# A change to a kernel

A Trainium2 kernel in raw Bass. Each change is traced through the code before it is run; then its result is given, and at the end why.

## The inputs

From the reference program:

~~~python
kernel_name = 'mk_prb_d1_jaxref_r8_e2b032'
_drawn_inputs = setup_inputs
def setup_inputs(seed: int=0):
    np.random.seed(seed)
    _w = jnp.asarray
    def _L0_attn_setup():
        import jax, jax.numpy as jnp
        import numpy as np
        B, S, E, H, D = (4, 256, 128, 16, 64)
        def _large_negative_number(dtype):
            return jnp.asarray(-0.7 * jnp.finfo(dtype).max, dtype=dtype)
        key = jax.random.key(seed)
        k1, k2, k3 = jax.random.split(key, 3)
        x = jax.random.normal(k1, (B, S, E), dtype=jnp.float32)
        qkv_w = jax.random.normal(k2, (E, H, 3 * D), dtype=jnp.float32) * (1.0 / np.sqrt(E))
        qkv_b = jnp.zeros((H, 3 * D), dtype=jnp.float32)
        out_w = jax.random.normal(k3, (H, D, E), dtype=jnp.float32) * (1.0 / np.sqrt(H * D))
        out_b = jnp.zeros((E,), dtype=jnp.float32)
        return {'x': x, 'qkv_w': qkv_w, 'qkv_b': qkv_b, 'out_w': out_w, 'out_b': out_b}
    _L0_attn_in = _L0_attn_setup()
    def _L0_ffn_setup():
        import jax, jax.numpy as jnp
        import numpy as np
        DIM = 128
        def _reference_tuple_inner(x, W_r, W_k, W_v, mu_r, mu_k):
            B, T, C = x.shape
            x_prev = jnp.concatenate([jnp.zeros((B, 1, C), x.dtype), x[:, :-1, :]], axis=1)
            xr = mu_r * x + (1.0 - mu_r) * x_prev
            xk = mu_k * x + (1.0 - mu_k) * x_prev
            r = jax.nn.sigmoid(jnp.einsum('btc,dc->btd', xr, W_r))
            k = jnp.einsum('btc,dc->btd', xk, W_k)
            k_act = jnp.square(jax.nn.relu(k))
            out = r * jnp.einsum('btc,dc->btd', k_act, W_v)
            new_state = x[:, -1, :]
            return (out, new_state)
        key = jax.random.key(seed)
        ks = jax.random.split(key, 6)
        B, T, C = (8, 256, DIM)
        x = jax.random.normal(ks[0], (B, T, C), dtype=jnp.float32)
        s = 1.0 / np.sqrt(C)
        W_r = jax.random.uniform(ks[1], (C, C), jnp.float32, -s, s)
        W_k = jax.random.uniform(ks[2], (C, C), jnp.float32, -s, s)
        W_v = jax.random.uniform(ks[3], (C, C), jnp.float32, -s, s)
        mu_r = jax.random.uniform(ks[4], (C,), jnp.float32)
        mu_k = jax.random.uniform(ks[5], (C,), jnp.float32)
        return {'x': x, 'W_r': W_r, 'W_k': W_k, 'W_v': W_v, 'mu_r': mu_r, 'mu_k': mu_k}
    _L0_ffn_in = _L0_ffn_setup()
    _d = {'L0_attn_x': _L0_attn_in['x'], 'L0_attn_qkv_w': _L0_attn_in['qkv_w'], 'L0_attn_qkv_b': _L0_attn_in['qkv_b'], 'L0_attn_out_w': _L0_attn_in['out_w'], 'L0_attn_out_b': _L0_attn_in['out_b'], 'L0_ffn_W_r': _L0_ffn_in['W_r'], 'L0_ffn_W_k': _L0_ffn_in['W_k'], 'L0_ffn_W_v': _L0_ffn_in['W_v'], 'L0_ffn_mu_r': _L0_ffn_in['mu_r'], 'L0_ffn_mu_k': _L0_ffn_in['mu_k']}
    _x0 = _d['L0_attn_x']
    _d['L0_attn_x'] = jax.random.normal(jax.random.fold_in(jax.random.key(seed), 1), (16, 256, 128), dtype=_x0.dtype)
    del _x0
    return _d
def setup_inputs(seed=0):
    import zlib
    import numpy as np
    out = dict(_drawn_inputs(seed))
    spreads = {'L0_attn_qkv_b': (0.0, 0.1), 'L0_attn_out_b': (0.0, 0.1)}
    factors = {'L0_ffn_W_r': 3.264, 'L0_ffn_mu_r': 6.42}
    for name, (base, spread) in spreads.items():
        noise = np.random.default_rng([zlib.crc32(name.encode()), seed]).standard_normal(out[name].shape)
        drawn = base * np.exp(spread * noise) if base else spread * noise
        out[name] = jnp.asarray(drawn.astype(out[name].dtype))
    for name, factor in factors.items():
        out[name] = (out[name] * factor).astype(out[name].dtype)
    return out
~~~

## The kernel

This version passes the check below.

~~~python
from contextlib import ExitStack
import concourse.bass as bass
from concourse import mybir
ALU = mybir.AluOpType
ACT = mybir.ActivationFunctionType
F32 = mybir.dt.float32
F32R = mybir.dt.float32r
P = 128
BATCHES, TOKENS, E = 16, 256, 128
HEADS, D = 16, 64
PAIRS = HEADS // 2
QB = TOKENS // P
CAUSAL = P + TOKENS
EPS = 1e-5
MASKED = -0.7 * 3.4028234663852886e38
HIGHEST = 3.4e38
STEPS = 4
GROUP = HEADS // STEPS
GROUP_COLS = GROUP * D
PAIRS_PER = GROUP // 2
START, LAST = -4, 2 * STEPS - 1
JOBS = ((("qk", 2), ("qk", 3), ("v", 0), ("v", 1)),
        (("qk", 4), ("qk", 5), ("v", 2), ("mix_rk",)),
        (("qk", 6), ("qk", 7), ("v", 3), ("xT",)),
        (("qk", 0), ("qk", 1), ("mix_v",)))
AHEAD = {(2, "xT"), (3, "qk")}
KINDS = ("mix_rk", "mix_v", "qk", "v", "xT")
DVE_HEADS = (0, 2, 3)
ACT_HEADS = (1,)
DVE_NORMS = (0, 2)
POOL_NORMS = (1, 3)
HALVES = (slice(0, D), slice(D, P))
BLOCK_COLS = (slice(0, P), slice(P, CAUSAL))
CHUNKS = (slice(0, 4), slice(4, 8), slice(8, 16))
def chunk_of(head):
    return next(n for n, heads in enumerate(CHUNKS) if head < heads.stop)
class Step:
    def __init__(self, turn, c):
        self.turn, self.c = turn, c
        self.t = c % STEPS
    def back(self, n):
        return Step(self.turn, self.c - n)
    def number(self):
        return self.turn * STEPS + self.c if isinstance(self.turn, int) else None
    def batch(self, ahead=0):
        n = self.number()
        return n is None or 0 <= n // STEPS + ahead < BATCHES
    def count(self, per_batch, so_far):
        return self.turn * per_batch + (self.c // STEPS) * per_batch + so_far
    def heads(self, k):
        return self.count(HEADS, self.t * GROUP + k + 1)
    def groups(self):
        return self.count(STEPS, self.t + 1)
    def copies(self, k):
        of = DVE_HEADS if k in DVE_HEADS else ACT_HEADS
        return self.count(STEPS * len(of), self.t * len(of) + of.index(k) + 1)
    def norms(self, k):
        of = DVE_NORMS if k in DVE_NORMS else POOL_NORMS
        return self.count(STEPS * len(of), self.t * len(of) + of.index(k) + 1)
    def ahead(self, i):
        return int((self.t, JOBS[self.t][i][0]) in AHEAD)
    def has_job(self, i):
        return i < len(JOBS[self.t]) and self.batch(self.ahead(i))
    def job(self, i):
        kind, *what = JOBS[self.t][i]
        per, at = {"qk": PAIRS, "v": STEPS}.get(kind, 1), what[0] if what else 0
        return self.count(per, per * self.ahead(i) + at + 1)
    def job_before(self, i):
        if i >= 2:
            return self, i - 2
        s = self.back(1)
        return s, max(n for n in range(len(JOBS[s.t])) if n % 2 == i % 2)
def build(nc, x, xT, qkv_w, qkv_b, out_w, out_b, w_r, w_k, w_v, mu_r, mu_k, outT):
    with ExitStack() as ctx:
        def sb(name, shape, dt=F32):
            return ctx.enter_context(nc.sbuf_tensor(name, shape, dt))
        def bank(name):
            return ctx.enter_context(nc.psum_tensor(name, [P, 512], F32))
        def sem(name):
            return ctx.enter_context(nc.semaphore(name))
        wqkv = sb("wqkv", [E, HEADS, 3 * D])
        wq = [sb("wq_hi", [E, HEADS, D], F32R), sb("wq_lo", [E, HEADS, D], F32R)]
        wk = [sb("wk_hi", [E, HEADS, D], F32R), sb("wk_lo", [E, HEADS, D], F32R)]
        wv = [sb("wv_hi", [E, HEADS, D], F32R), sb("wv_lo", [E, HEADS, D], F32R)]
        bias = sb("bias", [P, 3, PAIRS])
        wo = sb("wo", [P, PAIRS, E])
        bo = sb("bo", [E, 1])
        bo_all = sb("bo_all", [E, 1])
        wr_sb, wk_sb, wv_sb = sb("mix_wr", [E, E]), sb("mix_wk", [E, E]), sb("mix_wv", [E, E])
        mu = sb("mu", [E, 2])
        ident = sb("ident", [P, P])
        mask = sb("mask", [P, CAUSAL])
        rsqrt_exp = sb("rsqrt_exp", [P, QB])
        eps = sb("eps", [P, QB])
        clear = sb("clear", [P, GROUP + 1])
        x_in = sb("x_in", [P, QB, E])
        stats = sb("stats", [P, QB, 6])
        mean_var = sb("mean_var", [P, QB, 2])
        var_eps = sb("var_eps", [P, QB])
        rstd = sb("rstd", [P, QB])
        centred = sb("centred", [P, QB, E])
        xn = sb("xn", [P, QB, E])
        xnT = sb("xnT", [E, 1 + TOKENS])
        xnT_hi, xnT_lo = sb("xnT_hi", [E, TOKENS], F32R), sb("xnT_lo", [E, TOKENS], F32R)
        qk = sb("qk", [P, PAIRS, 2 * TOKENS])
        v = sb("v", [P, QB, HEADS * D])
        x_res = sb("x_res", [E, TOKENS])
        x_step = sb("x_step", [E, TOKENS])
        x_mix = sb("x_mix", [E, 2, TOKENS])
        r_tanh = sb("r_tanh", [E, TOKENS])
        k_relu = sb("k_relu", [E, TOKENS])
        k_act = sb("k_act", [E, TOKENS])
        gated = sb("gated", [E, TOKENS])
        rest = sb("rest", [E, TOKENS])
        y = sb("y", [E, TOKENS])
        scores = sb("scores", [P, GROUP, CAUSAL])
        neg_top = sb("neg_top", [P, GROUP, QB])
        probs = sb("probs", [P, 2, GROUP, CAUSAL])
        total = sb("total", [P, GROUP, QB])
        inv_total = sb("inv_total", [P, GROUP, QB])
        probsT = sb("probsT", [P, 2, GROUP, CAUSAL])
        attnT = sb("attnT", [P, 2, PAIRS_PER, TOKENS])
        ps_head = [bank(f"ps_head{k}") for k in range(GROUP)]
        ps_attn = bank("ps_attn")
        ps_out = bank("ps_out")
        ps_side = [bank("ps_side0"), bank("ps_side1")]
        qkv_w_in = [sem(f"qkv_w_in{n}") for n in range(len(CHUNKS))]
        small_in = sem("small_in")
        weights_in = sem("weights_in")
        x_in_loaded = sem("x_in_loaded")
        x_res_loaded = sem("x_res_loaded")
        y_free = sem("y_free")
        mask_parts = sem("mask_parts")
        consts_ready = sem("consts_ready")
        hi_ready = sem("hi_ready")
        weights_split = sem("weights_split")
        v_bias_done = sem("v_bias_done")
        bo_done = sem("bo_done")
        stats_done = sem("stats_done")
        mean_done = sem("mean_done")
        var_done = sem("var_done")
        rstd_done = sem("rstd_done")
        centred_done = sem("centred_done")
        xn_done = sem("xn_done")
        xnT_done = sem("xnT_done")
        xnT_hi_done = sem("xnT_hi_done")
        xnT_split = sem("xnT_split")
        side_done = {k: sem(f"side_{k}_done") for k in KINDS}
        qk_ready = sem("qk_ready")
        v_ready = sem("v_ready")
        step_done = sem("step_done")
        mix_done = sem("mix_done")
        relu_done = sem("relu_done")
        k_act_done = sem("k_act_done")
        gated_done = sem("gated_done")
        residue_done = sem("residue_done")
        scores_done = sem("scores_done")
        masked_done = sem("masked_done")
        exp_done = sem("exp_done")
        inv_done = sem("inv_done")
        norm_dve = sem("norm_dve")
        norm_pool = sem("norm_pool")
        turned = sem("turned")
        probsT_dve = sem("probsT_dve")
        probsT_act = sem("probsT_act")
        pv_done = sem("pv_done")
        attnT_done = sem("attnT_done")
        out_done = sem("out_done")
        y_done = sem("y_done")
        side_free = {"xT": xnT_hi_done, "qk": qk_ready, "v": v_ready, "mix_rk": relu_done, "mix_v": gated_done}
        block = ctx.enter_context(nc.Block())
        SMALL_LOADS, WEIGHT_LOADS, CONSTS = 4, 4, 5
        def wait(eng, signal, n):
            if not isinstance(n, int) or n > 0:
                eng.wait_ge(signal, n)
        def copied(k):
            return probsT_dve if k in DVE_HEADS else probsT_act
        def run(eng, step_work):
            for c in range(START, STEPS):
                step_work(Step(0, c))
            with eng.Fori(1, BATCHES - 1) as turn:
                for c in range(STEPS):
                    step_work(Step(turn, c))
            for c in range(LAST + 1):
                step_work(Step(BATCHES - 1, c))
        def tokens(first):
            return slice(first, first + TOKENS) if isinstance(first, int) else bass.ds(first, TOKENS)
        def columns(s, ahead):
            return tokens((s.turn + (s.c // STEPS + ahead)) * TOKENS)
        def rows(s, ahead):
            first = s.turn * TOKENS + (s.c // STEPS + ahead) * TOKENS
            return x[tokens(first), :].rearrange("(b p) e -> p b e", p=P)
        @block.sync
        def _(sync):
            def load_weights():
                for n, heads in enumerate(CHUNKS):
                    sync.dma_start(wqkv[:, heads, :], qkv_w[:, heads, :]).then_inc(qkv_w_in[n], 16)
                sync.dma_start(wr_sb[:], w_r).then_inc(weights_in, 16)
                sync.dma_start(wk_sb[:], w_k).then_inc(weights_in, 16)
                sync.dma_start(wv_sb[:], w_v).then_inc(weights_in, 16)
                sync.dma_start(wo[:], out_w.rearrange("(c p) e -> p c e", p=P)).then_inc(weights_in, 16)
            def step_work(s):
                if s.t == 0 and s.batch(1):
                    wait(sync, xn_done, s.count(1, 1))
                    sync.dma_start(x_in[:], rows(s, 1)).then_inc(x_in_loaded, 16)
                if s.number() == START:
                    load_weights()
                if s.t == 3 and s.batch(-1):
                    wait(sync, y_done, s.count(1, 0))
                    sync.dma_start(outT[:, columns(s, -1)], y[:]).then_inc(y_free, 16)
                if s.t == 3 and s.batch():
                    sync.dma_start(x_res[:], xT[:, columns(s, 0)]).then_inc(x_res_loaded, 16)
            run(sync, step_work)
            sync.wait_ge(y_free, 16 * (BATCHES + 1))
        @block.gpsimd
        def _(pool):
            pool.memset(ident[:], 0.0).then_inc(mask_parts, 1)
            pool.memset(mask[:], 0.0).then_inc(mask_parts, 1)
            pool.memset(xnT[:, 0:1], 0.0).then_inc(mask_parts, 1)
            pool.memset(y[:], 0.0).then_inc(y_free, 16)
            pool.memset(rsqrt_exp[:], -0.5).then_inc(consts_ready, 1)
            pool.memset(eps[:], EPS).then_inc(consts_ready, 1)
            pool.wait_ge(mask_parts, 3)
            pool.affine_select(out=ident[:], in_=ident[:], compare_op=ALU.not_equal, fill=1.0, base=0,
                               pattern=[[-1, P]], channel_multiplier=1).then_inc(consts_ready, 1)
            for diagonal in (slice(0, P), slice(CAUSAL - P, CAUSAL)):
                pool.affine_select(out=mask[:, diagonal], in_=mask[:, diagonal], compare_op=ALU.is_ge,
                                   fill=MASKED, base=0, pattern=[[-1, P]],
                                   channel_multiplier=1).then_inc(consts_ready, 1)
            pool.wait_ge(consts_ready, CONSTS)
            def norm_head(s, k):
                if s.batch():
                    wait(pool, inv_done, s.heads(k))
                    for b, cols in enumerate(BLOCK_COLS):
                        block_probs = probs[:, s.t % 2, k, cols]
                        width = cols.stop - cols.start
                        last = pool.tensor_tensor(block_probs, block_probs,
                                                  inv_total[:, k, b:b + 1].to_broadcast([P, width]), ALU.mult)
                    last.then_inc(norm_pool, 1)
            def step_work(s):
                norm_head(s.back(1), 3)
                if s.t == 1 and s.batch(1):
                    wait(pool, mean_done, s.count(1, 2))
                    pool.tensor_tensor(var_eps[:], mean_var[:, :, 1], eps[:], ALU.add).then_inc(var_done, 1)
                    wait(pool, var_done, s.count(1, 2))
                    wait(pool, xn_done, s.count(1, 1))
                    pool.tensor_tensor(rstd[:], var_eps[:], rsqrt_exp[:], ALU.pow).then_inc(rstd_done, 1)
                    wait(pool, side_done["xT"], s.count(1, 1))
                    pool.tensor_tensor(centred[:], x_in[:], mean_var[:, :, 0:1].to_broadcast([P, QB, E]),
                                       ALU.subtract).then_inc(centred_done, 1)
                    wait(pool, rstd_done, s.count(1, 2))
                    wait(pool, centred_done, s.count(1, 2))
                    pool.tensor_tensor(xn[:], centred[:], rstd[:, :, None].to_broadcast([P, QB, E]),
                                       ALU.mult).then_inc(xn_done, 1)
                if s.t == 2 and s.batch():
                    wait(pool, relu_done, s.count(1, 1))
                    pool.tensor_tensor(k_act[:], k_relu[:], k_relu[:], ALU.mult).then_inc(k_act_done, 1)
                if s.t == 3 and s.batch(1):
                    wait(pool, xnT_done, s.count(1, 2))
                    wait(pool, mix_done, s.count(1, 1))
                    pool.tensor_tensor(x_step[:], xnT[:, 1:], xnT[:, 0:TOKENS],
                                       ALU.subtract).then_inc(step_done, 1)
                norm_head(s, 1)
            run(pool, step_work)
        @block.tensor
        def _(pe):
            pe.wait_ge(consts_ready, CONSTS)
            def split_product(out, weights, acts):
                parts = ((0, 0), (0, 1), (1, 0))
                for n, (a, b) in enumerate(parts):
                    mm = pe.matmul(out, weights[a], acts[b], start=(n == 0), stop=(n == len(parts) - 1))
                return mm
            def side_work(s, i):
                if not s.has_job(i):
                    return
                kind, *what = JOBS[s.t][i]
                out = ps_side[i % 2]
                last, n = s.job_before(i)
                if last.has_job(n):
                    wait(pe, side_free[JOBS[last.t][n][0]], last.job(n))
                if kind == "xT":
                    wait(pe, xn_done, s.job(i))
                    for b in range(QB):
                        mm = pe.transpose(out[:, b * P:(b + 1) * P], xn[:, b, :], ident[:])
                elif kind == "qk":
                    if s.number() is not None and s.number() < STEPS:
                        pe.wait_ge(weights_split, 3 * chunk_of(2 * what[0]) + 2)
                    wait(pe, xnT_split, s.count(1, 1 + s.ahead(i)))
                    pair = slice(2 * what[0], 2 * what[0] + 2)
                    acts = (xnT_hi[:], xnT_lo[:])
                    split_product(out[:, 0:TOKENS], [w[:, pair, :] for w in wq], acts)
                    mm = split_product(out[:, TOKENS:2 * TOKENS], [w[:, pair, :] for w in wk], acts)
                elif kind == "v":
                    group = what[0]
                    if s.number() is not None and s.number() < STEPS:
                        pe.wait_ge(weights_split, 3 * chunk_of((group + 1) * GROUP - 1) + 3)
                    wait(pe, xnT_split, s.count(1, 1))
                    heads = slice(group * GROUP, (group + 1) * GROUP)
                    for b in range(QB):
                        block_tokens = slice(b * P, (b + 1) * P)
                        mm = split_product(out[:, b * GROUP_COLS:(b + 1) * GROUP_COLS],
                                           (xnT_hi[:, block_tokens], xnT_lo[:, block_tokens]),
                                           [w[:, heads, :] for w in wv])
                elif kind == "mix_rk":
                    wait(pe, mix_done, s.count(1, 1))
                    if s.number() is not None and s.number() < STEPS:
                        pe.wait_ge(weights_in, 16 * WEIGHT_LOADS)
                    pe.matmul(out[:, 0:TOKENS], wr_sb[:], x_mix[:, 0, :], start=True, stop=True)
                    mm = pe.matmul(out[:, TOKENS:2 * TOKENS], wk_sb[:], x_mix[:, 1, :], start=True, stop=True)
                elif kind == "mix_v":
                    wait(pe, k_act_done, s.count(1, 1))
                    mm = pe.matmul(out[:, 0:TOKENS], wv_sb[:], k_act[:], start=True, stop=True)
                mm.then_inc(side_done[kind], 1)
            def score_pair(s, j):
                pair = PAIRS_PER * s.t + j
                wait(pe, qk_ready, s.count(PAIRS, pair + 1))
                before = s.back(2)
                for k in (2 * j, 2 * j + 1):
                    wait(pe, copied(k), before.copies(k))
                    if not before.batch():
                        wait(pe, masked_done, s.back(1).heads(k))
                for b, cols in ((1, BLOCK_COLS[1]), (0, BLOCK_COLS[0])):
                    for n, at in enumerate(HALVES):
                        mm = pe.matmul(ps_head[2 * j + n][:, cols], qk[at, pair, b * P:(b + 1) * P],
                                       qk[at, pair, TOKENS:TOKENS + (b + 1) * P], start=True, stop=True)
                mm.then_inc(scores_done, 1)
            def turn_head(s, k):
                u = s.back(1)
                if u.batch():
                    wait(pe, norm_dve if k in DVE_NORMS else norm_pool, u.norms(k))
                    if s.batch():
                        wait(pe, masked_done, s.heads(k))
                    else:
                        wait(pe, copied(k), s.back(2).copies(k))
                    for n in range(CAUSAL // P):
                        cols = slice(n * P, (n + 1) * P)
                        mm = pe.transpose(ps_head[k][:, cols], probs[:, u.t % 2, k, cols], ident[:])
                    mm.then_inc(turned, 1)
            def out_work(s):
                u = s.back(3)
                if u.batch():
                    wait(pe, attnT_done, u.groups())
                    if u.t == 0:
                        wait(pe, y_done, u.count(1, 0))
                        if u.number() == 0:
                            pe.wait_ge(bo_done, 1)
                    for j in range(PAIRS_PER):
                        mm = pe.matmul(ps_out[:, 0:TOKENS], wo[:, PAIRS_PER * u.t + j, :], attnT[:, u.t % 2, j, :],
                                       start=(u.t == 0 and j == 0), stop=(u.t == STEPS - 1 and j == PAIRS_PER - 1))
                    if u.t == STEPS - 1:
                        mm.then_inc(out_done, 1)
            def pv_work(s):
                u = s.back(2)
                if u.batch():
                    for k in (DVE_HEADS[-1], ACT_HEADS[-1]):
                        wait(pe, copied(k), u.copies(k))
                    wait(pe, v_ready, u.groups())
                    wait(pe, attnT_done, u.back(1).groups())
                    for j in range(PAIRS_PER):
                        first = j * TOKENS
                        for b, (queries, cols) in enumerate(((slice(first, first + TOKENS), slice(0, TOKENS)),
                                                             (slice(first + P, first + TOKENS), slice(TOKENS, CAUSAL)))):
                            for n, at in enumerate(HALVES):
                                h = GROUP * u.t + 2 * j + n
                                mm = pe.matmul(ps_attn[at, queries], v[:, b, h * D:(h + 1) * D],
                                               probsT[:, u.t % 2, 2 * j + n, cols], start=(b == 0), stop=(b == QB - 1))
                    mm.then_inc(pv_done, 1)
            def step_work(s):
                if s.batch():
                    for j in range(PAIRS_PER):
                        score_pair(s, j)
                side_work(s, 0)
                side_work(s, 1)
                turn_head(s, 0)
                turn_head(s, 1)
                side_work(s, 2)
                turn_head(s, 2)
                turn_head(s, 3)
                side_work(s, 3)
                if s.number() == 1:
                    pe.wait_ge(weights_in, 16 * WEIGHT_LOADS)
                    pe.wait_ge(small_in, 16 * SMALL_LOADS)
                    for p in range(PAIRS):
                        mm = pe.matmul(ps_out[:, 0:1], wo[:, p, :], bias[:, 2, p:p + 1],
                                       start=(p == 0), stop=(p == PAIRS - 1))
                    mm.then_inc(v_bias_done, 1)
                out_work(s)
                pv_work(s)
            run(pe, step_work)
        @block.scalar
        def _(act):
            act.dma_start(bias[:], qkv_b).then_inc(small_in, 16)
            act.dma_start(mu[:, 0:1], mu_r).then_inc(small_in, 16)
            act.dma_start(mu[:, 1:2], mu_k).then_inc(small_in, 16)
            act.dma_start(bo[:], out_b).then_inc(small_in, 16)
            def upper_weights(c):
                heads = CHUNKS[c]
                act.wait_ge(qkv_w_in[c], 16)
                for n, w in enumerate((wq, wk, wv)):
                    act.copy(w[0][:, heads, :], wqkv[:, heads, n * D:(n + 1) * D]).then_inc(hi_ready, 1)
            def side_work(s, i):
                if not s.has_job(i):
                    return
                kind, *what = JOBS[s.t][i]
                out = ps_side[i % 2]
                wait(act, side_done[kind], s.job(i)) if kind != "mix_v" else None
                if kind == "qk":
                    p = what[0]
                    for n, cols in enumerate((slice(0, TOKENS), slice(TOKENS, 2 * TOKENS))):
                        last = act.activation(qk[:, p, cols], out[:, cols], ACT.Identity, bias=bias[:, n, p:p + 1])
                    last.then_inc(qk_ready, 1)
                elif kind == "v":
                    group = what[0]
                    wait(act, pv_done, s.count(STEPS, group + 1 - STEPS))
                    act.copy(v[:, :, group * GROUP_COLS:(group + 1) * GROUP_COLS],
                             out[:].rearrange("p (b c) -> p b c", b=QB)).then_inc(v_ready, 1)
                elif kind == "xT":
                    wait(act, mix_done, s.count(1, 1))
                    wait(act, xnT_split, s.count(1, 1))
                    if s.number() is not None and s.number() < 0:
                        act.wait_ge(mask_parts, 3)
                    act.copy(xnT[:, 1:], out[:, 0:TOKENS]).then_inc(xnT_done, 1)
                    act.copy(xnT_hi[:], out[:, 0:TOKENS]).then_inc(xnT_hi_done, 1)
                elif kind == "mix_rk":
                    wait(act, gated_done, s.count(1, 0))
                    act.activation(r_tanh[:], out[:, 0:TOKENS], ACT.Tanh, scale=0.5)
                    act.activation(k_relu[:], out[:, TOKENS:2 * TOKENS],
                                   ACT.Relu).then_inc(relu_done, 1)
            def exp_head(s, k):
                if s.batch():
                    wait(act, masked_done, s.heads(k))
                    wait(act, turned, s.back(2).heads(k))
                    for b, cols in enumerate(BLOCK_COLS):
                        last = act.activation(probs[:, s.t % 2, k, cols], scores[:, k, cols], ACT.Exp,
                                              bias=neg_top[:, k, b:b + 1], scale=-1.0,
                                              accum_out=total[:, k, b:b + 1])
                    last.then_inc(exp_done, 1)
            def copy_head(s, k):
                u = s.back(1)
                if u.batch():
                    wait(act, turned, u.heads(k))
                    wait(act, pv_done, u.back(2).groups())
                    act.copy(probsT[:, u.t % 2, k, :], ps_head[k][:, 0:CAUSAL]).then_inc(probsT_act, 1)
            def step_work(s):
                u = s.back(3)
                if u.batch():
                    wait(act, pv_done, u.groups())
                    act.copy(attnT[:, u.t % 2, :, :], ps_attn[:]).then_inc(attnT_done, 1)
                exp_head(s, 0)
                side_work(s, 0)
                exp_head(s, 1)
                side_work(s, 1)
                exp_head(s, 2)
                copy_head(s, 1)
                side_work(s, 2)
                exp_head(s, 3)
                side_work(s, 3)
                if s.number() == START:
                    upper_weights(0)
                    upper_weights(1)
                    act.wait_ge(small_in, 16 * SMALL_LOADS)
                if s.number() == -1:
                    upper_weights(2)
            run(act, step_work)
        @block.vector
        def _(dve):
            def lower_weights(c):
                heads = CHUNKS[c]
                for n, w in enumerate((wq, wk, wv)):
                    dve.wait_ge(hi_ready, 3 * c + n + 1)
                    dve.tensor_tensor(w[1][:, heads, :], wqkv[:, heads, n * D:(n + 1) * D],
                                      w[0][:, heads, :].bitcast(F32), ALU.subtract).then_inc(weights_split, 1)
            def top_head(s, k):
                if s.batch():
                    if k % 2 == 0:
                        wait(dve, scores_done, s.count(PAIRS, PAIRS_PER * s.t + k // 2 + 1))
                    wait(dve, exp_done, s.back(1).heads(k))
                    dve.memset(clear[:, k:k + 1], 0.0)
                    for b, cols in enumerate(BLOCK_COLS):
                        last = dve.tensor_tensor_reduce(scores[:, k, cols], ps_head[k][:, cols],
                                                        mask[:, cols], -D ** -0.5, HIGHEST, ALU.add, ALU.min,
                                                        neg_top[:, k, b:b + 1])
                    last.then_inc(masked_done, 1)
            def invert_head(s, k):
                if s.batch():
                    wait(dve, exp_done, s.heads(k))
                    if k in POOL_NORMS:
                        wait(dve, norm_pool, s.back(1).norms(k))
                    dve.reciprocal(inv_total[:, k, :], total[:, k, :]).then_inc(inv_done, 1)
            def norm_head(s, k):
                if s.batch():
                    wait(dve, inv_done, s.heads(k))
                    for b, cols in enumerate(BLOCK_COLS):
                        block_probs = probs[:, s.t % 2, k, cols]
                        last = dve.tensor_scalar(block_probs, block_probs, inv_total[:, k, b:b + 1], None,
                                                 ALU.mult)
                    last.then_inc(norm_dve, 1)
            def copy_head(s, k):
                u = s.back(1)
                if u.batch():
                    wait(dve, turned, u.heads(k))
                    wait(dve, pv_done, u.back(2).groups())
                    dve.tensor_copy(probsT[:, u.t % 2, k, :], ps_head[k][:, 0:CAUSAL]).then_inc(probsT_dve, 1)
            def mix_work(s):
                if s.t == 0 and s.batch(-1):
                    wait(dve, gated_done, s.count(1, 0))
                    wait(dve, x_res_loaded, s.count(16, 0))
                    dve.scalar_tensor_tensor(out=rest[:], in0=gated[:], scalar=0.5, in1=x_res[:],
                                             op0=ALU.mult, op1=ALU.add).then_inc(residue_done, 1)
                if s.t == 0 and s.batch():
                    wait(dve, step_done, s.count(1, 1))
                    wait(dve, side_done["mix_rk"], s.count(1, 0))
                    for n in range(2):
                        last = dve.scalar_tensor_tensor(out=x_mix[:, n, :], in0=x_step[:], scalar=mu[:, n:n + 1],
                                                        in1=xnT[:, 0:TOKENS], op0=ALU.mult, op1=ALU.add)
                    last.then_inc(mix_done, 1)
                if s.t == 1 and s.batch(1):
                    wait(dve, x_in_loaded, s.count(16, 32))
                    for b in range(QB):
                        last = dve.bn_stats(stats[:, b, :], x_in[:, b, :])
                    last.then_inc(stats_done, 1)
                    wait(dve, stats_done, s.count(1, 2))
                    wait(dve, xn_done, s.count(1, 1))
                    dve.memset(clear[:, GROUP:GROUP + 1], 0.0)
                    for b in range(QB):
                        last = dve.bn_aggr(mean_var[:, b, :], stats[:, b, :])
                    last.then_inc(mean_done, 1)
                if s.t == 3 and s.batch(-1):
                    wait(dve, out_done, s.count(1, 0))
                    wait(dve, residue_done, s.count(1, 0))
                    wait(dve, y_free, s.count(16, 0))
                    dve.scalar_tensor_tensor(out=y[:], in0=ps_out[:, 0:TOKENS], scalar=bo_all[:, 0:1],
                                             in1=rest[:], op0=ALU.add, op1=ALU.add).then_inc(y_done, 1)
            def late_work(s):
                if s.t == 2 and s.batch(1):
                    wait(dve, xnT_hi_done, s.count(1, 2))
                    dve.tensor_tensor(xnT_lo[:], xnT[:, 1:], xnT_hi[:].bitcast(F32),
                                      ALU.subtract).then_inc(xnT_split, 1)
                if s.t == 3 and s.batch():
                    wait(dve, side_done["mix_v"], s.count(1, 1))
                    wait(dve, residue_done, s.count(1, 0))
                    dve.scalar_tensor_tensor(out=gated[:], in0=r_tanh[:], scalar=1.0, in1=ps_side[0][:, 0:TOKENS],
                                             op0=ALU.add, op1=ALU.mult).then_inc(gated_done, 1)
            def step_work(s):
                u = s.back(1)
                top_head(s, 0)
                invert_head(u, 3)
                top_head(s, 1)
                top_head(s, 2)
                top_head(s, 3)
                mix_work(s)
                invert_head(s, 0)
                copy_head(s, 0)
                norm_head(s, 0)
                invert_head(s, 1)
                copy_head(s, 2)
                copy_head(s, 3)
                invert_head(s, 2)
                late_work(s)
                norm_head(s, 2)
                if s.number() == -3:
                    lower_weights(0)
                if s.number() == -2:
                    lower_weights(1)
                    dve.wait_ge(small_in, 16 * SMALL_LOADS)
                    dve.wait_ge(consts_ready, CONSTS)
                if s.number() == 0:
                    lower_weights(2)
                if s.number() == 1:
                    dve.wait_ge(v_bias_done, 1)
                    dve.tensor_tensor(bo_all[:], ps_out[:, 0:1], bo[:], ALU.add).then_inc(bo_done, 1)
            run(dve, step_work)
def kernel(L0_attn_x, L0_attn_qkv_w, L0_attn_qkv_b, L0_attn_out_w, L0_attn_out_b,
           L0_ffn_W_r, L0_ffn_W_k, L0_ffn_W_v, L0_ffn_mu_r, L0_ffn_mu_k):
    import numpy as np
    from concourse import bacc
    from concourse.bass_utils import run_bass_kernel_spmd
    flat = np.asarray(L0_attn_x).reshape(BATCHES * TOKENS, E)
    by_pair = np.asarray(L0_attn_qkv_b).reshape(PAIRS, 2, 3, D).transpose(1, 3, 2, 0).reshape(P, 3, PAIRS)
    arrays = {
        "x": flat, "xT": flat.T, "qkv_w": L0_attn_qkv_w, "qkv_b": by_pair,
        "out_w": np.asarray(L0_attn_out_w).reshape(HEADS * D, E), "out_b": np.asarray(L0_attn_out_b).reshape(E, 1),
        "w_r": np.asarray(L0_ffn_W_r).T, "w_k": np.asarray(L0_ffn_W_k).T, "w_v": np.asarray(L0_ffn_W_v).T,
        "mu_r": np.asarray(L0_ffn_mu_r).reshape(E, 1), "mu_k": np.asarray(L0_ffn_mu_k).reshape(E, 1),
    }
    arrays = {name: np.ascontiguousarray(a) for name, a in arrays.items()}
    nc = bacc.Bacc("TRN2", target_bir_lowering=False, num_devices=1)
    args = [nc.dram_tensor(name, a.shape, F32, kind="ExternalInput").ap() for name, a in arrays.items()]
    outT = nc.dram_tensor("outT", (E, BATCHES * TOKENS), F32, kind="ExternalOutput").ap()
    build(nc, *args, outT)
    r = run_bass_kernel_spmd(nc, [arrays], core_ids=[0])
    return np.ascontiguousarray(r.results[0]["outT"].T).reshape(BATCHES, TOKENS, E)
~~~

## The check

Each version is built for the chip and then run in the instruction-level simulator with its race detector on. The run must end, and the outputs must be finite and agree with the reference within bounds. A version can fail by a data race, a semaphore race, a deadlock, NaN or inf, wrong values, a read of memory that it has not written, or a refusal by the build. The simulator fills memory that was never written with NaN and refuses most reads of bytes that still belong to an earlier tile.

## Change 1, to the kernel above

~~~diff
--- before.py
+++ after.py
@@ -18,7 +18,7 @@
 GROUP = HEADS // STEPS
 GROUP_COLS = GROUP * D
 PAIRS_PER = GROUP // 2
-START, LAST = -4, 2 * STEPS - 1
+START, LAST = -4, 2 * STEPS - 2
 JOBS = ((("qk", 2), ("qk", 3), ("v", 0), ("v", 1)),
         (("qk", 4), ("qk", 5), ("v", 2), ("mix_rk",)),
         (("qk", 6), ("qk", 7), ("v", 3), ("xT",)),
@@ -66,7 +66,7 @@
         per, at = {"qk": PAIRS, "v": STEPS}.get(kind, 1), what[0] if what else 0
         return self.count(per, per * self.ahead(i) + at + 1)
     def job_before(self, i):
-        if i >= 2:
+        if i >= 2 and self.has_job(i - 2):
             return self, i - 2
         s = self.back(1)
         return s, max(n for n in range(len(JOBS[s.t])) if n % 2 == i % 2)
@@ -205,10 +205,10 @@
                     sync.dma_start(x_in[:], rows(s, 1)).then_inc(x_in_loaded, 16)
                 if s.number() == START:
                     load_weights()
-                if s.t == 3 and s.batch(-1):
+                if s.t == 2 and s.batch(-1):
                     wait(sync, y_done, s.count(1, 0))
                     sync.dma_start(outT[:, columns(s, -1)], y[:]).then_inc(y_free, 16)
-                if s.t == 3 and s.batch():
+                if s.t == 2 and s.batch():
                     sync.dma_start(x_res[:], xT[:, columns(s, 0)]).then_inc(x_res_loaded, 16)
             run(sync, step_work)
             sync.wait_ge(y_free, 16 * (BATCHES + 1))
@@ -337,7 +337,7 @@
                         mm = pe.transpose(ps_head[k][:, cols], probs[:, u.t % 2, k, cols], ident[:])
                     mm.then_inc(turned, 1)
             def out_work(s):
-                u = s.back(3)
+                u = s.back(2)
                 if u.batch():
                     wait(pe, attnT_done, u.groups())
                     if u.t == 0:
@@ -369,6 +369,7 @@
                 if s.batch():
                     for j in range(PAIRS_PER):
                         score_pair(s, j)
+                pv_work(s)
                 side_work(s, 0)
                 side_work(s, 1)
                 turn_head(s, 0)
@@ -385,7 +386,6 @@
                                        start=(p == 0), stop=(p == PAIRS - 1))
                     mm.then_inc(v_bias_done, 1)
                 out_work(s)
-                pv_work(s)
             run(pe, step_work)
         @block.scalar
         def _(act):
@@ -435,6 +435,11 @@
                                               bias=neg_top[:, k, b:b + 1], scale=-1.0,
                                               accum_out=total[:, k, b:b + 1])
                     last.then_inc(exp_done, 1)
+            def attn_out(s):
+                u = s.back(2)
+                if u.batch():
+                    wait(act, pv_done, u.groups())
+                    act.copy(attnT[:, u.t % 2, :, :], ps_attn[:]).then_inc(attnT_done, 1)
             def copy_head(s, k):
                 u = s.back(1)
                 if u.batch():
@@ -442,18 +447,15 @@
                     wait(act, pv_done, u.back(2).groups())
                     act.copy(probsT[:, u.t % 2, k, :], ps_head[k][:, 0:CAUSAL]).then_inc(probsT_act, 1)
             def step_work(s):
-                u = s.back(3)
-                if u.batch():
-                    wait(act, pv_done, u.groups())
-                    act.copy(attnT[:, u.t % 2, :, :], ps_attn[:]).then_inc(attnT_done, 1)
                 exp_head(s, 0)
+                exp_head(s, 1)
+                attn_out(s)
                 side_work(s, 0)
-                exp_head(s, 1)
+                exp_head(s, 2)
                 side_work(s, 1)
-                exp_head(s, 2)
                 copy_head(s, 1)
+                exp_head(s, 3)
                 side_work(s, 2)
-                exp_head(s, 3)
                 side_work(s, 3)
                 if s.number() == START:
                     upper_weights(0)
@@ -525,7 +527,7 @@
                     for b in range(QB):
                         last = dve.bn_aggr(mean_var[:, b, :], stats[:, b, :])
                     last.then_inc(mean_done, 1)
-                if s.t == 3 and s.batch(-1):
+                if s.t == 2 and s.batch(-1):
                     wait(dve, out_done, s.count(1, 0))
                     wait(dve, residue_done, s.count(1, 0))
                     wait(dve, y_free, s.count(16, 0))
~~~

### Trace

1. The diff in order.
 - `LAST` goes from 7 to 6, so the tail of batch 15 runs c = 0..6.
 - `job_before` uses the same step's job i-2 only if that job exists; this touches the `ps_side` waits.
 - The sync store of `y` and load of `x_res` move from t = 3 to t = 2.
 - `out_work` uses `s.back(2)`: `ps_out`, `attnT`, `out_done`.
 - `pv_work` moves up, right after the scores: `ps_attn`, `probsT`, `v`, `pv_done`.
 - ACT gets `attn_out` (back 2) after exp 1. Exp 1 now precedes side 0, exp 2 precedes side 1, and exp 3 precedes side 2.
 - The DVE `y` operation moves to t = 2.

2. Tail. Does c = 6 finish everything? Group (15,3) is scored at c=3, turned and copied at c=4, multiplied by v at c=5 (`u = s.back(2)`), copied by `attn_out` at c=5 and projected at c=5, giving `out_done` 16. At c=6, t = 2 and number 66: `batch(-1)` tests 66//4-1 = 15, true. DVE waits `out_done` 16, `residue_done` 16 and `y_free` 256, which is the memset's 16 plus 15 stores. Sync waits `y_done` 16 and stores; the closing wait 16*17 = 272 is met. Nothing at c=7 had a live batch except the old `y`.

3. Prologue. At c=-2, `batch(-1)` and `batch()` are false, so there is no store or `x_res` load. At c=2, `batch(-1)` is false and `x_res` for batch 0 is loaded. At c=2, `out_work` has u = group 0: it waits `attnT_done` 1, `y_done` 0 and `bo_done` 1. The bias matmul into `ps_out` was issued at step 1, and DVE increments `bo_done` at the end of its step 1, after reading `ps_out`. At step 1 u is -1, so out_work does nothing there. `wo` is loaded, by PE's own `weights_in` wait at step 1.

4. `x_res`: can the load at (n,2) overwrite data still being read? Batch n-1's data is read by `rest` at DVE (n,0). Sync first passes `wait(sync, y_done, s.count(1, 0))`, value n, and that `y` was issued after DVE waited `residue_done` n. The read has therefore completed. The load is consumed at (n+1,0) under `x_res_loaded` 16(n+1). No two loads are in flight on that semaphore.

5. `y` and `rest`: at (n,2) DVE waits `y_free` 16n, which is the memset plus all n-1 earlier stores. `rest` is next written at (n+1,0), after DVE waits `gated_done` n+1, which `gated` at (n,3) raises behind this `y` in the DVE queue; `gated` at (n,3) also waits `residue_done` n. Every value has only one way to be reached.

6. `ps_out`: group (n,0) starts at PE (n,2) with `start`, waiting `y_done` n. That `y` needs `out_done` n, from group (n-1,3) at PE (n,1), earlier in the PE queue. Cycle? DVE reaches `mix_work` (n,2) after top_heads of (n,2), whose scores PE issues at the head of the same step. No edge returns to the waiting out_work. The bank is read only behind `out_done` and rewritten only behind `y_done`.

7. Moved `pv_work`: at step s it waits copies of group s-2, made in step s-1 from `turn_head(s-1)`, all earlier in PE order. `v_ready`: groups 0 and 1 are written at t=0, 2 at t=1, 3 at t=2, while they are needed at t=2, 3 and the next batch's 0, 1. `ps_attn` is rewritten only behind `attnT_done` of u-1, which ACT makes in step s-1. Conversely, v 2 at (n,1) waits for pv of (n-1,2) at PE (n,0), and v 3 at (n,2) for pv at (n,1).

8. `attnT` slot reuse: `attn_out` for group u writes slot u%2, last read by out_work of group u-2 at PE step u. It waits pv of u, issued at PE step u+2. The Trainium skill's TensorE page says matmuls start and complete in program order, so `pv_done` covers those reads.

9. ACT order: exp 0 and 1 of s need masks from DVE's top_heads, which need scores and exp of s-1. `attn_out` needs the pv, also ahead of side work on PE. PE side 2 needs side 0 consumed, which ACT does before exp 2. Copy 1 needs `turn_head(s,1)`, before PE side 2. PE turn 3 needs Pool's norm 3 of s-1, needing DVE `invert_head(u, 3)`, which needs exp 3 of s-1. `exp_head` waits `turned` of s-2, made in PE step s-1. `late_work` at t=2 needs ACT side 3 (xT), whose PE transpose needs only norms of s-1 and `xn`. No cycle appears.

10. Exp 3 ahead of side 2 removes an indirect order: previously exp 3's completion came after the side-2 copy on ACT. Who relied on it? At (15,3), `qk` 0 ahead has no batch 16, so mix_v at i=2 found no job 0 and took no wait, though v 3 at (15,2) still had `ps_side[0]` to be read. The new `self.has_job(i - 2)` falls to s.back(1), n = max of {0,2} = 2, `("v", 3)`, giving `wait(pe, v_ready, 64)`. That closes it. ACT reaches v 3 needing only pv of (14,3), done at (15,1).

11. The same rule elsewhere: at c=-2, xT at i=3 falls back to c=-3's mix_rk, which has no batch, and `ps_side[1]` is unused so far. At c=-1, `qk` 1 waits `xnT_hi_done` 1. At c=0, `qk` 2 at i=0 looks back to mix_v at c=-1, absent: is `qk` 0's bank read finished? PE's `score_pair(s, 0)` and `(s, 1)` first wait `qk_ready` 1 and 2, so yes. In turns 1..14 all jobs exist.

12. Other buffers: `probs` slots are guarded by `turned` of s-2, `scores` by `exp_done`, `probsT` by `pv_done` of u-2, and `total` by `masked_done`, which for head 3 follows invert 3 on DVE. `r_tanh` and `k_relu` are rewritten behind `gated_done`. `attn_out` uses the old operands, ACT reading PSUM fp32 and writing SBUF fp32, so it stays legal; no space is added.

13. Weighing: counts, drain and reuse all hold. The riskiest new access is mix_v's write into `ps_side[0]` at (15,3), closed by the `job_before` line; next is the earlier `x_res` load, closed by the `y_done` wait. The forecast is that the check is passed.

Verdict before the run: it passes the check (chance of passing: 91 in 100).

### Result

The version passed the check. It also gave the right result on a Trainium2 chip.

## Why change 1 passed

A near version failed with a data race:

~~~text
PsumBankConflict: PSUM bank conflict (core 0): PE WRITE(ps_side0) and the earlier Activation READ(ps_side0) both use PSUM bank 6, partitions 0-31, and nothing orders them: the earlier instruction is Activation instruction #1024 and engine PE is only synchronized with Activation instructions through #1023.
Prior Instruction I-1749 : ACT TensorCopy wait:S[pv_done]>=60 out=[dt.float32@v_set+768:[[2048, 128], [1024, 2], [1, 256]]] in=[dt.float32@ps_side0_set:[[512, 128], [1, 512]]]  update:S[v_ready]++1
[cut]
~~~

From that version to this one:

~~~diff
--- before.py
+++ after.py
@@ -67,5 +67,5 @@
         return self.count(per, per * self.ahead(i) + at + 1)
     def job_before(self, i):
-        if i >= 2:
+        if i >= 2 and self.has_job(i - 2):
             return self, i - 2
         s = self.back(1)
~~~

The weakest place is `mix_v` at (15,3), which overwrites `ps_side[0]` after ACT's copy of `("v", 3)` at (15,2). Job 0 there is `("qk", 0)` ahead, for a batch that does not exist. The line `if i >= 2 and self.has_job(i - 2):` therefore falls back to step (15,2), job 2, and PE takes `wait(pe, v_ready, 64)`.

The near version differs only in that line. It chose the absent job 0, so `if last.has_job(n)` skipped the wait. Its message names this reader: `v_set+768` is group 3, and `pv_done` >= 60 is 15*4. The PE writer is not named, but the code has only one PE write to `ps_side[0]` after that copy, the `mix_v` matmul at (15,3).

The original kernel had the same `if i >= 2:` but ACT ran `exp_head(s, 3)` after `side_work(s, 2)`. DVE's `invert_head(u, 3)` waits for that exp before `top_head(s, 1)`, and PE's `turn_head(s, 1)` waits for that mask before `mix_v`. The change puts exp 3 first, so this chain no longer covers the copy. Synchronization through #1023 but not #1024 fits that; #1023 is likely exp 3.

The deciding rule, from the message and the Trainium skill's PSUM page, is that two engines' accesses to one bank and quadrant must be ordered. The separate chip run gave right results.

The trace in hindsight. The forecast was right; step 10 decided it, and its 64 recounts as 15*4+4.

Step 6, "read only behind `out_done`": DVE also reads `ps_out[:, 0:1]` behind `v_bias_done`, and the first rewrite waits `bo_done`, as step 3 had it.

Step 9, "needs only norms of s-1 and `xn`": PE reaches that transpose behind `turn_head`, which also waits `masked_done`, and behind the previous bank reader.

Step 10, "needing only pv of (14,3)": ACT also waits `side_done["v"]` 64.

None of these changes the finding. The pass leaves no race or deadlock reported in the moved `y`, `x_res` and pv work.

To carry over. When a reorder moves one engine's signalling instruction ahead of a PSUM read, recheck which later writers were ordered by that signal, especially in the last batch, where a skipped job takes its wait with it.
